# A change to a kernel

A Trainium2 kernel in raw Bass. Each change is traced through the code before it is run; then its result is given, and at the end why.

## The inputs

From the reference program:

~~~python
kernel_name = 'mk_adaln_ffn_d1_seqx_r2_d1fd78'
~~~

The reference program's inputs, by name, type and shape:

~~~text
x: float32 [8, 512, 1024]
cond_2048: float32 [8, 1024]
L0_cond_Wq: float32 [512, 512]
L0_cond_Wk: float32 [512, 512]
L0_cond_Wv: float32 [512, 512]
L0_cond_b: float32 [1]
L0_ffn_weight: int8 [1024, 1024]
L0_ffn_w_scale: float32 [1024, 1]
L0_ffn_bias: float32 [1024]
~~~

## The kernel

This version passes the check below. Parts that the changes do not touch are left out, as marked.

~~~python
from contextlib import ExitStack
import concourse.bass as bass
from concourse import mybir
ALU = mybir.AluOpType
ACT = mybir.ActivationFunctionType
AX_X = mybir.AxisListType.X
F32 = mybir.dt.float32
F32R = mybir.dt.float32r
BF16 = mybir.dt.bfloat16
F16 = mybir.dt.float16
I8 = mybir.dt.int8
I32 = mybir.dt.int32
P = 128
B, C, T = 8, 512, 1024
H, DH = 16, 32
GH = P // DH
G = H // GH
STEPS = B * G
CT = C // P
TT = T // P
N = 512
QH = T // N
NEG = -1e30
LIFT = 2.0 ** 33
EPS = 1e-07
MAGIC = 1.5 * 2.0 ** 23
ROW_BIAS = 3 * DH
ROW_MAX = ROW_BIAS + 2
ROWS = ROW_MAX + 2
UNITS = QH * TT * GH
MAXES = GH * TT * QH
ROWMAXES = GH * TT // 2
NEGS = 2
BANKS = 3
SUMMED = TT - 2
RING = 8
MAX_SLOT = 12
PRODUCTS = (1, 1, 0, 1,  0, 1, 0, 1,  2, 1, 2, 1,  1, 1, 1, 1,  1, 0, 1, 1,  1, 1, 0, 0,  0, 1, 1, 1,  1, 1, 1, 1,
            1, 1, 1, 1,  1, 1, 1, 1,  1, 1, 2, 1,  1, 2, 1, 2,  1, 1, 2, 1,  2, 1, 1, 1,  1, 1, 1, 1,  1, 1, 1, 1)
assert sum(PRODUCTS) == MAXES
def wait(eng, sem, value):
    if not isinstance(value, int) or value > 0:
        eng.wait_ge(sem, value)
def max_products(s, par, t, main, ahead):
    if t >= MAX_SLOT:
        first = sum(PRODUCTS[MAX_SLOT:t])
        return [(s + 1, 1 - par, first + k) for k in range(PRODUCTS[t])] if ahead else []
    first = MAXES - sum(PRODUCTS[t:MAX_SLOT])
    return [(s, par, first + k) for k in range(PRODUCTS[t])] if main else []
def uses_before(n, per_step, s, each=1):
    if n >= BANKS:
        return each * per_step * s + each * (n - BANKS + 1)
    return each * per_step * (s - 1) + each * (max(k for k in range(per_step) if k % BANKS == n) + 1)
def project(nc, x, mask, wqT, wkT, wvT, qk_d, v_d, bias_d, cond_b, fw, wT, ws_rep, fb_rep, w_scale, f_bias):
    QHI, QLO, KHI, KLO = range(4)
    with ExitStack() as ctx:
        sb = lambda name, shape, dt: ctx.enter_context(nc.sbuf_tensor(name, shape, dt))
        sem = lambda name: ctx.enter_context(nc.semaphore(name))
        w_raw = sb("w_raw", [P, CT, C], F32)
        w_hi = sb("w_hi", [P, 3, CT, C], F32R)
        w_lo = sb("w_lo", [P, 3, CT, C], F32R)
        x_raw = sb("x_raw", [P, CT, T], F32)
        x_hi = sb("x_hi", [P, 2, CT, T], F32R)
        x_lo = sb("x_lo", [P, 2, CT, T], F32R)
        mask_rep = sb("mask_rep", [P, 2, T], F32)
        k_scaled = sb("k_scaled", [P, 2, N], F32)
        part_hi = sb("part_hi", [P, 2, T], F32R)
        part_lo = sb("part_lo", [P, 2, T], F32R)
        v_out = sb("v_out", [P, 2, C], F32)
        m8 = sb("m8", [B, T], F32)
        b8 = sb("b8", [B, 1], F32)
        bias8 = sb("bias8", [B, T], F32)
        bias_hi = sb("bias_hi", [B, T], F32R)
        bias_lo = m8[:, :].bitcast(F32R)
        banks = [ctx.enter_context(nc.psum_tensor(f"proj{i}", [P, N], F32)) for i in range(8)]
        w_loaded = sem("w_loaded")
        w_hi_done = sem("w_hi_done")
        w_lo_done = sem("w_lo_done")
        x_loaded = sem("x_loaded")
        mask_loaded = [sem(f"mask_loaded{i}") for i in range(2)]
        x_hi_done = sem("x_hi_done")
        x_lo_done = sem("x_lo_done")
        proj_done = sem("proj_done")
# ... lines 84 to 86 left out
        k_hi_done = sem("k_hi_done")
        k_lo_done = sem("k_lo_done")
        v_done = sem("v_done")
        part_stored = [sem(f"part_stored{i}") for i in range(2)]
        v_stored = [sem(f"v_stored{i}") for i in range(2)]
        small_loaded = sem("small_loaded")
        bias_a = sem("bias_a")
        bias_b = sem("bias_b")
        bias_c = sem("bias_c")
        bias_hi_done = sem("bias_hi_done")
        bias_lo_done = sem("bias_lo_done")
        bias_stored = sem("bias_stored")
# ... lines 99 to 102 left out
        weights = [wqT, wkT, wvT]
        GROUPS = 3 * TT
        STAGES = 2 * CT
        block = ctx.enter_context(nc.Block())
        def each_pair(eng, body):
            for b in range(2):
                body(b, b)
            with eng.Fori(1, B // 2) as pair:
                for par in range(2):
                    body(2 * pair + par, par)
        @block.sync
        def _(sp):
            sp.dma_start(m8[:, :], mask[:, :]).then_inc(small_loaded, 16)
            sp.dma_start(b8[:, :], cond_b.rearrange("(o n) -> o n", o=1).to_broadcast([B, 1])).then_inc(small_loaded, 16)
            for w in range(3):
                wait(sp, w_lo_done, w)
                sp.dma_start(w_raw[:, :, :], weights[w].rearrange("(a p) o -> p a o", p=P)).then_inc(w_loaded, 16)
                if w == 0:
                    sp.dma_start(x_raw[:, :, :], x[0:C, :].rearrange("(a p) t -> p a t", p=P)).then_inc(x_loaded, 16)
                    sp.dma_start(mask_rep[:, 0, :], mask[0:1, :].to_broadcast([P, T])).then_inc(mask_loaded[0], 16)
            sp.wait_ge(w_lo_done, 3)
            sp.dma_start(w8_words, wT.rearrange("(a p) n -> p a n", p=P)).then_inc(fw_loaded, 16)
            sp.dma_start(ws_rep[:, :], w_scale.rearrange("n o -> o n").to_broadcast([P, T])).then_inc(fw_loaded, 16)
            sp.dma_start(fb_rep[:, :], f_bias.rearrange("(o n) -> o n", o=1).to_broadcast([P, T])).then_inc(fw_loaded, 16)
            sp.wait_ge(bias_hi_done, 1)
            sp.wait_ge(bias_lo_done, 1)
            for g in range(G):
                for part, rows in ((0, bias_hi), (1, bias_lo)):
                    sp.dma_start(bias_d[part].rearrange("(b g) t -> g b t", g=G)[g], rows[:, :].bitcast(F32)).then_inc(bias_stored, 16)
            def batch(b, par, last=False):
                if not last:
                    sp.wait_ge(x_lo_done, CT * (b + 1))
                    sp.wait_ge(x_hi_done, CT * (b + 1))
                    sp.dma_start(x_raw[:, :, :], x[bass.ds((b + 1) * C, C), :].rearrange("(a p) t -> p a t", p=P)).then_inc(x_loaded, 16)
                    wait(sp, k_scaled_done, TT * b)
                    sp.dma_start(mask_rep[:, 1 - par, :], mask[bass.ds(b + 1, 1), :].to_broadcast([P, T])).then_inc(mask_loaded[1 - par], 16)
                for e in range(STAGES):
                    kind, g = divmod(e, CT)
                    done_hi, done_lo = ((q_hi_done, q_lo_done), (k_hi_done, k_lo_done))[kind]
                    sp.wait_ge(done_hi, TT * b + 2 * g + 2)
                    sp.wait_ge(done_lo, TT * b + 2 * g + 2)
                    rows = bass.ds((b * G + g) * P, P)
                    sp.dma_start(qk_d[2 * kind][rows, :], part_hi[:, e % 2, :].bitcast(F32)).then_inc(part_stored[e % 2], 16)
                    sp.dma_start(qk_d[2 * kind + 1][rows, :], part_lo[:, e % 2, :].bitcast(F32)).then_inc(part_stored[e % 2], 16)
                for tt in range(TT):
                    sp.wait_ge(v_done, TT * b + tt + 1)
                    sp.dma_start(v_d[bass.ds(b * G, G), :, tt, :].rearrange("g p o -> p g o"),
                                 v_out[:, tt % 2, :].rearrange("p (g o) -> p g o", g=G)).then_inc(v_stored[tt % 2], 16)
            for b in range(2):
                batch(b, b)
            with sp.Fori(1, B // 2 - 1) as pair:
                for par in range(2):
                    batch(2 * pair + par, par)
            batch(B - 2, 0)
            batch(B - 1, 1, last=True)
            sp.wait_ge(bias_stored, 16 * 2 * G)
            for i in range(2):
                sp.wait_ge(part_stored[i], 32 * B * STAGES // 2)
                sp.wait_ge(v_stored[i], 16 * B * TT // 2)
        @block.tensor
        def _(pe):
            def batch(b, par):
                for n in range(GROUPS):
                    kind, i = divmod(n, TT)
                    if isinstance(b, int) and b == 0 and i == 0:
                        pe.wait_ge(w_hi_done, kind + 1)
                        pe.wait_ge(w_lo_done, kind + 1)
                    if n == 0:
                        pe.wait_ge(x_hi_done, CT * (b + 1))
                        pe.wait_ge(x_lo_done, CT * (b + 1))
                    if kind == 0:
                        wait(pe, v_done, TT * (b - 1) + i + 1)
                    elif kind == 1:
                        pe.wait_ge(q_lo_done, TT * b + i + 1)
                    else:
                        pe.wait_ge(k_scaled_done, TT * b + i + 1)
                    terms = [(a, wp, xp) for a in range(CT) for wp, xp in ((w_hi, x_hi), (w_hi, x_lo), (w_lo, x_hi))]
                    for k, (a, wp, xp) in enumerate(terms):
                        if kind < 2:
                            g, th = divmod(i, 2)
                            lhsT = wp[:, kind, a, g * P:(g + 1) * P]
                            rhs = xp[:, par, a, th * N:(th + 1) * N]
                        else:
                            lhsT = xp[:, par, a, i * P:(i + 1) * P]
                            rhs = wp[:, kind, a, :]
                        mm = pe.matmul(banks[i][:, :], lhsT, rhs, start=(k == 0), stop=(k == len(terms) - 1))
                    mm.then_inc(proj_done, 1)
            each_pair(pe, batch)
        @block.scalar
        def _(act):
            def split_x(b, par):
                act.wait_ge(x_loaded, 16 * (b + 1))
                for a in range(CT):
                    if a == 0:
                        wait(act, proj_done, GROUPS * (b - 1))
                    nc.scalar.activation(x_hi[:, par, a, :], x_raw[:, a, :], ACT.Copy).then_inc(x_hi_done, 1)
            for w in range(3):
                act.wait_ge(w_loaded, 16 * (w + 1))
                nc.scalar.activation(w_hi[:, w, :, :], w_raw[:, :, :], ACT.Copy).then_inc(w_hi_done, 1)
                if w == 0:
                    split_x(0, 0)
            act.wait_ge(bias_c, 2)
            nc.scalar.activation(bias_hi[:, :], bias8[:, :], ACT.Copy).then_inc(bias_hi_done, 1)
            def batch(b, par, last=False):
                for n in range(GROUPS):
                    kind, i = divmod(n, TT)
                    g, th = divmod(i, 2)
                    half = slice(th * N, (th + 1) * N)
                    if kind < 2:
                        slot = (kind * CT + g) % 2
                        if th == 0:
                            wait(act, part_stored[slot], 32 * (b * STAGES // 2 + (kind * CT + g) // 2))
                    if kind == 0:
                        act.wait_ge(proj_done, GROUPS * b + n + 1)
                        nc.scalar.activation(part_hi[:, slot, half], banks[i][:, :], ACT.Copy).then_inc(q_hi_done, 1)
                    elif kind == 1:
                        act.wait_ge(k_scaled_done, TT * b + i + 1)
                        nc.scalar.activation(part_hi[:, slot, half], k_scaled[:, i % 2, :], ACT.Copy).then_inc(k_hi_done, 1)
                    else:
                        act.wait_ge(proj_done, GROUPS * b + n + 1)
                        wait(act, v_stored[i % 2], 16 * (b * TT // 2 + i // 2))
                        nc.scalar.activation(v_out[:, i % 2, :], banks[i][:, :], ACT.Copy).then_inc(v_done, 1)
                    if n == TT - 1 and not last:
                        split_x(b + 1, 1 - par)
            for b in range(2):
                batch(b, b)
            with act.Fori(1, B // 2 - 1) as pair:
                for par in range(2):
                    batch(2 * pair + par, par)
            batch(B - 2, 0)
            batch(B - 1, 1, last=True)
        @block.vector
        def _(dve):
            for w in range(3):
                dve.wait_ge(w_hi_done, w + 1)
                nc.vector.tensor_tensor(w_lo[:, w, :, :], w_raw[:, :, :], w_hi[:, w, :, :].bitcast(F32),
                                        ALU.subtract).then_inc(w_lo_done, 1)
                if w == 0:
                    dve.wait_ge(small_loaded, 32)
                    nc.vector.tensor_scalar(bias8[:, :], m8[:, :], -1.0, 1.0, ALU.mult, ALU.add).then_inc(bias_a, 1)
                    dve.wait_ge(bias_a, 1)
                    nc.vector.tensor_scalar(m8[:, :], m8[:, :], b8[:, 0:1], None, ALU.mult).then_inc(bias_b, 1)
                    dve.wait_ge(bias_b, 1)
                    nc.vector.scalar_tensor_tensor(bias8[:, :], bias8[:, :], NEG, m8[:, :],
                                                   ALU.mult, ALU.add).then_inc(bias_c, 1)
                    dve.wait_ge(bias_c, 1)
                    nc.vector.tensor_scalar(bias8[:, :], bias8[:, :], 1.0 / LIFT, None, ALU.mult).then_inc(bias_c, 1)
            dve.wait_ge(bias_hi_done, 1)
            nc.vector.tensor_tensor(bias_lo[:, :], bias8[:, :], bias_hi[:, :].bitcast(F32),
                                    ALU.subtract).then_inc(bias_lo_done, 1)
            dve.wait_ge(fw_loaded, 48)
            nc.vector.tensor_copy(fw[:, :, :], w8).then_inc(fw_done, 1)
            def batch(b, par):
                for i in range(TT):
                    g, th = divmod(i, 2)
                    dve.wait_ge(q_hi_done, TT * b + i + 1)
                    nc.vector.tensor_tensor(part_lo[:, g % 2, th * N:(th + 1) * N], banks[i][:, :],
                                            part_hi[:, g % 2, th * N:(th + 1) * N].bitcast(F32),
                                            ALU.subtract).then_inc(q_lo_done, 1)
                for i in range(TT):
                    th = i % 2
                    if i == 0:
                        dve.wait_ge(mask_loaded[par], 16 * (b // 2 + 1) if isinstance(b, int) else 8 * (b - par) + 16)
                    dve.wait_ge(proj_done, GROUPS * b + TT + i + 1)
                    wait(dve, k_lo_done, TT * b + i - 1)
                    nc.vector.scalar_tensor_tensor(k_scaled[:, i % 2, :], banks[i][:, :], float(DH) ** -0.5,
                                                   mask_rep[:, par, th * N:(th + 1) * N],
                                                   ALU.mult, ALU.mult).then_inc(k_scaled_done, 1)
            each_pair(dve, batch)
        @block.gpsimd
        def _(pool):
            def split_x(b, par):
                for a in range(CT):
                    pool.wait_ge(x_hi_done, CT * b + a + 1)
                    nc.gpsimd.tensor_tensor(x_lo[:, par, a, :], x_raw[:, a, :], x_hi[:, par, a, :].bitcast(F32),
                                            ALU.subtract).then_inc(x_lo_done, 1)
            split_x(0, 0)
            def batch(b, par, last=False):
                if not last:
                    split_x(b + 1, 1 - par)
                for i in range(TT):
                    g, th = divmod(i, 2)
                    pool.wait_ge(k_hi_done, TT * b + i + 1)
                    nc.gpsimd.tensor_tensor(part_lo[:, g % 2, th * N:(th + 1) * N], k_scaled[:, i % 2, :],
                                            part_hi[:, g % 2, th * N:(th + 1) * N].bitcast(F32),
                                            ALU.subtract).then_inc(k_lo_done, 1)
            for b in range(2):
                batch(b, b)
            with pool.Fori(1, B // 2 - 1) as pair:
                for par in range(2):
                    batch(2 * pair + par, par)
            batch(B - 2, 0)
            batch(B - 1, 1, last=True)
def attend(nc, x, qk_d, v_d, bias_d, recip_d, fw, ws_rep, fb_rep, out):
    with ExitStack() as ctx:
        sb = lambda name, shape, dt: ctx.enter_context(nc.sbuf_tensor(name, shape, dt))
        psum = lambda name: ctx.enter_context(nc.psum_tensor(name, [P, N], F32))
        sem = lambda name: ctx.enter_context(nc.semaphore(name))
        q_stack = [sb(f"q_stack{i}", [P, QH, GH, N], F32R) for i in range(2)]
        k_stack = [sb(f"k_stack{i}", [P, GH, T], F32R) for i in range(2)]
        v_in = sb("v_in", [P, 2, TT, P], F32)
        probs = sb("probs", [P, RING, GH, N], F32)
        acc = sb("acc", [P, QH, GH, N], F32)
# ... lines 306 to 329 left out
        misc16 = misc[:, :].bitcast(BF16)
        const_set = sem("const_set")
        zeroed = sem("zeroed")
        k_loaded = [sem(f"k_loaded{i}") for i in range(2)]
        q1_loaded = [sem(f"q1_loaded{i}") for i in range(2)]
        q2_loaded = [sem(f"q2_loaded{i}") for i in range(2)]
        v_loaded = [sem(f"v_loaded{i}") for i in range(2)]
        res_loaded = sem("res_loaded")
        max_rows = [sem(f"max_rows{i}") for i in range(2)]
# ... lines 339 to 369 left out
        ADDS = SUMMED - 1
        LOADS_K = 16 * 5
        LOADS_Q = 16 * 3
        MAX_ROWS = 16 * 2
        block = ctx.enter_context(nc.Block())
        def all_steps(eng, body):
            body(-1, 1, main=False, prev=False)
            body(0, 0, prev=False)
            body(1, 1)
            body(2, 0)
            with eng.Fori(1, STEPS // 2 - 1) as pair:
                body(2 * pair + 1, 1)
                body(2 * pair + 2, 0)
            body(STEPS - 1, 1, ahead=False)
            body(STEPS, 0, main=False, ahead=False)
        def uses(s, par):
            return (s - par) // 2 + 1
        @block.sync
        def _(sp):
            def load_q(s, par, half, loaded):
                rows = lambda part: qk_d[part][bass.ds(s * P, P), half * N:(half + 1) * N].rearrange("(h r) t -> r h t", h=GH)
                for k, part in enumerate((0, 0, 1)):
                    sp.dma_start(q_stack[par][k * DH:(k + 1) * DH, half, :, :].bitcast(F32), rows(part)).then_inc(loaded[par], 16)
            def load_k(s, par):
                rows = lambda part: qk_d[part][bass.ds(s * P, P), :].rearrange("(h r) t -> r h t", h=GH)
                for k, part in enumerate((2, 3, 2)):
                    sp.dma_start(k_stack[par][k * DH:(k + 1) * DH, :, :].bitcast(F32), rows(part)).then_inc(k_loaded[par], 16)
                for part in range(2):
                    row = bias_d[part][bass.ds(s, 1), :].rearrange("o (h t) -> o h t", h=1).to_broadcast([1, GH, T])
                    sp.dma_start(k_stack[par][ROW_BIAS + part:ROW_BIAS + part + 1, :, :].bitcast(F32), row).then_inc(k_loaded[par], 16)
            def store_max(par, chunk):
                for part, rows in ((0, max_hi), (1, max_lo)):
                    dst = q_stack[par][ROW_MAX + part:ROW_MAX + part + 1, chunk, :, :]
                    sp.dma_start(dst.bitcast(F32), rows[:, chunk, :].bitcast(F32)).then_inc(max_rows[chunk], 16)
            def gather_sums(s, half):
                sp.wait_ge(sums_out, 2 * s + half + 1)
                sp.dma_start(recips[:, half, :], sums[0:P:DH, half, :]).then_inc(sums_gathered, 16)
            def spread_recips(s, half):
                sp.wait_ge(recip_done, 2 * s + half + 1)
                sp.dma_start(recip_d[half].rearrange("h (j c) -> (h j) c", j=DH), recips[:, half, :]).then_inc(recip_stored, 16)
                sp.wait_ge(recip_stored, 16 * (2 * s + half + 1))
                sp.dma_start(sums[:, half, :], recip_d[half].rearrange("h (o q) -> h o q", o=1).to_broadcast([GH, DH, N])).then_inc(recip_spread[half], 16)
            sp.wait_ge(const_set, 9)
            load_q(0, 0, 0, q1_loaded)
            load_k(0, 0)
            load_q(0, 0, 1, q2_loaded)
            sp.dma_start(v_in[:, 0, :, :], v_d[0]).then_inc(v_loaded[0], 16)
            load_q(1, 1, 0, q1_loaded)
            def step(s, par, prev=True, main=True, ahead=True):
                if main and ahead:
                    wait(sp, score_done, UNITS * s)
                    load_k(s + 1, 1 - par)
                    load_q(s + 1, 1 - par, 1, q2_loaded)
                    wait(sp, pv_done, QH * TT * s)
                    sp.dma_start(v_in[:, 1 - par, :, :], v_d[bass.ds(s + 1, 1)].rearrange("o p a c -> (o p) a c")).then_inc(v_loaded[1 - par], 16)
                if prev:
                    wait(sp, out_stored, 32 * (s - 1))
                    sp.dma_start(res[:, :], x[bass.ds((s - 1) * P, P), :]).then_inc(res_loaded, 16)
                if prev:
                    gather_sums(s - 1, 1)
# ... lines 430 to 433 left out
                    store_max(par, 1)
                if main and not (isinstance(s, int) and s + 2 >= STEPS):
                    sp.wait_ge(score_done, UNITS * s + UNITS // 2)
                    load_q(s + 2, par, 0, q1_loaded)
                if prev:
                    for half in range(2):
                        sp.wait_ge(res_done, 2 * (s - 1) + half + 1)
# ... lines 441 to 463 left out
        def _(pe):
# ... lines 465 to 471 left out
            def row_max(s, par, m):
                i, half = divmod(m, 2)
                chunk, h, qt = i // ROWMAXES, i // GH % GH, i % GH
                if m == 0:
                    pe.wait_ge(k_loaded[par], LOADS_K * uses(s, par))
                    pe.wait_ge(q1_loaded[par], LOADS_Q * uses(s, par))
                if m == MAXES // 2:
                    pe.wait_ge(q2_loaded[par], LOADS_Q * uses(s, par))
                wait(pe, neg_half_done, uses_before(m, MAXES, s, NEGS))
                pe.matmul(rowmax[m % BANKS][:, :], q_stack[par][0:ROW_MAX, chunk, h, qt * P:(qt + 1) * P],
                               k_stack[par][0:ROW_MAX, h, half * N:(half + 1) * N], start=True, stop=True).then_inc(rowmax_done, 1)
# ... lines 483 to 504 left out
            def turn_max(s, chunk):
                pe.wait_ge(neg_max_done, 2 * s + chunk + 1)
                pe.transpose(misc[0:ROWMAXES, 0:P], neg_max[:, chunk, :], ident[:, :]).then_inc(maxT_done, 1)
# ... lines 508 to 514 left out
            def step(s, par, prev=True, main=True, ahead=True):
                for t in range(UNITS):
# ... lines 517 to 562 left out
                    if t == 55 and ahead:
                        wait(pe, sums_out, 2 * s + 1)
                        turn_max(s + 1, 0)
                    for product in products[1:]:
                        row_max(*product)
            pe.wait_ge(const_set, 9)
            all_steps(pe, step)
        @block.scalar
        def _(act):
            def exps(s, t):
                half, kt, h = t // (TT * GH), t // GH % TT, t % GH
                if h == 0:
                    wait(act, pv_done, QH * TT * s + t // GH - RING + 1)
                    before = 2 * s + half
                    if kt < SUMMED:
                        wait(act, acc_done, ADDS * (before - 1) + max(kt, 1))
                    elif kt == SUMMED:
                        wait(act, sum_done, before)
                    else:
                        wait(act, pair_done, GH * before)
                act.wait_ge(score_done, UNITS * s + t + 1)
                nc.scalar.activation(probs[:, kt, h, :], score[t % BANKS][:, :], ACT.Exp).then_inc(exp_done, 1)
            def high_max(s, chunk):
                act.wait_ge(maxT_done, 2 * s + chunk + 1)
                wait(act, max_rows[chunk], MAX_ROWS * s)
                nc.scalar.activation(max_hi[:, chunk, :], misc[0:ROWMAXES, 0:P], ACT.Copy).then_inc(max_hi_done, 1)
# ... lines 589 to 592 left out
            def take_sums(s, half):
                act.wait_ge(sum_done, 2 * s + half + 1)
                nc.scalar.activation(sums[:, half, :], misc[:, :], ACT.Copy).then_inc(sums_out, 1)
# ... lines 596 to 609 left out
            def step(s, par, prev=True, main=True, ahead=True):
                for t in range(UNITS):
                    if main:
                        exps(s, t)
                    if t == 4 and prev:
                        take_y(s - 1, 1)
                    if t == 11 and prev:
                        take_sums(s - 1, 1)
                    if t == 17 and main:
                        high_max(s, 1)
                    if t in (27, 29) and prev:
                        round_rows(s - 1, (t - 27) // 2)
                    if t in (31, 33) and prev:
                        make_ints(s - 1, (t - 31) // 2)
                    if t == 36 and main:
                        take_y(s, 0)
                    if t in (37, 38) and prev:
                        take_qT(s - 1, t - 37)
                    if t == 53 and main:
                        take_sums(s, 0)
                    if t == 56 and ahead:
                        high_max(s + 1, 0)
            act.wait_ge(const_set, 9)
            all_steps(act, step)
        @block.vector
        def _(dve):
            for stack in q_stack:
                nc.vector.memset(stack[ROW_BIAS:P, :, :, :].bitcast(F32), LIFT).then_inc(const_set, 1)
            for stack in k_stack:
                nc.vector.memset(stack[ROW_BIAS:P, :, :].bitcast(F32), 1.0).then_inc(const_set, 1)
            nc.vector.memset(ones[:, :], 1.0).then_inc(const_set, 1)
            nc.vector.memset(magic[:, 0:1], MAGIC).then_inc(const_set, 1)
            nc.vector.memset(magic[:, 1:2], -MAGIC).then_inc(const_set, 1)
            def reduce(s, m):
                chunk, i, half = m // (MAXES // 2), m // QH % ROWMAXES, m % QH
                dve.wait_ge(rowmax_done, MAXES * s + m + 1)
                nc.vector.tensor_reduce(neg_half[:, chunk, i, half:half + 1], rowmax[m % BANKS][:, :],
                                        AX_X, ALU.max, negate=True).then_inc(neg_half_done, NEGS)
            def join_halves(s, chunk):
                dve.wait_ge(neg_half_done, NEGS * MAXES * s + NEGS * (chunk + 1) * MAXES // 2)
                nc.vector.tensor_tensor(neg_max[:, chunk, :], neg_half[:, chunk, :, 0], neg_half[:, chunk, :, 1],
                                        ALU.min).then_inc(neg_max_done, 1)
            def low_max(s, chunk):
                dve.wait_ge(max_hi_done, 2 * s + chunk + 1)
                nc.vector.tensor_tensor(max_lo[:, chunk, :], misc[0:ROWMAXES, 0:P],
                                        max_hi[:, chunk, :].bitcast(F32), ALU.subtract).then_inc(max_lo_done, 1)
            def recip(s, half):
                dve.wait_ge(sums_gathered, 16 * (2 * s + half + 1))
                nc.vector.reciprocal(recips[:, half, :], recips[:, half, :]).then_inc(recip_done, 1)
# ... lines 659 to 685 left out
            def step(s, par, prev=True, main=True, ahead=True):
                for t in range(UNITS):
                    if t in PAIRS_1 and prev:
                        add_pair(s - 1, 1, PAIRS_1.index(t))
                    if t == 18 and main:
                        low_max(s, 1)
                    if t == 14 and prev:
                        recip(s - 1, 1)
                    if t == 22 and prev:
                        normalise(s - 1, 1)
                    if t == 23 and prev:
                        scales(s - 1)
                    if t in PAIRS_0 and main:
                        add_pair(s, 0, PAIRS_0.index(t))
                    if t == 43 and prev:
                        scale_product(s - 1, 0)
                    if t == 48 and prev:
                        scale_product(s - 1, 1)
                    if t == 57 and ahead:
                        low_max(s + 1, 0)
                    if t == 58 and main:
                        recip(s, 0)
                    if t == 16 and prev:
                        normalise(s - 1, 0)
                    for own, _, m in max_products(s, par, t, main, ahead):
                        reduce(own, m)
                        if m % (MAXES // 2) == MAXES // 2 - 1:
                            join_halves(own, m // (MAXES // 2))
            all_steps(dve, step)
        @block.gpsimd
        def _(pool):
            for eye in (ident, ident16):
                nc.gpsimd.memset(eye[:, :], 0.0).then_inc(zeroed, 1)
            for k, eye in enumerate((ident, ident16)):
                pool.wait_ge(zeroed, 2)
                nc.gpsimd.affine_select(out=eye[:, :], in_=eye[:, :], compare_op=ALU.not_equal, fill=1.0, base=0,
                                        pattern=[[-1, P]], channel_multiplier=1).then_inc(const_set, 1)
            def add(s, half, k):
                unit = half * TT + k
                pool.wait_ge(exp_done, UNITS * s + GH * (unit + 1))
                if k == 1:
                    wait(pool, sum_done, 2 * (s - 1) + half + 1)
                    first = probs[:, 0, :, :]
                else:
                    pool.wait_ge(acc_done, ADDS * (2 * s + half) + k - 1)
                    first = acc[:, half, :, :]
                nc.gpsimd.tensor_tensor(acc[:, half, :, :], first, probs[:, k, :, :], ALU.add).then_inc(acc_done, 1)
            def finish(s, half):
                cols = slice(half * N, (half + 1) * N)
                pool.wait_ge(prod_done, 2 * s + half + 1)
                nc.gpsimd.tensor_tensor(half16[:, half, :], prod[:, half, :], fb_rep[:, cols], ALU.add).then_inc(half_done, 1)
                pool.wait_ge(half_done, 2 * s + half + 1)
                pool.wait_ge(res_loaded, 16 * (s + 1))
                nc.gpsimd.tensor_tensor(res[:, cols], res[:, cols], half16[:, half, :], ALU.add).then_inc(res_done, 1)
            def step(s, par, prev=True, main=True, ahead=True):
                if main:
                    for k in range(1, SUMMED):
                        add(s, 0, k)
                    for k in (1, 2):
                        add(s, 1, k)
                if prev:
                    for half in range(2):
                        finish(s - 1, half)
                if main:
                    for k in range(3, SUMMED):
                        add(s, 1, k)
            all_steps(pool, step)
def program(nc, x, mask, wqT, wkT, wvT, cond_b, wT, w_scale, f_bias, out):
    x = x.rearrange("b c t -> (b c) t")
    out = out.rearrange("b c t -> (b c) t")
    qk_d = [nc.dram_tensor(f"qk_part{i}", [B * C, T], F32, kind="Internal").ap() for i in range(4)]
    v_d = nc.dram_tensor("v_steps", [STEPS, P, TT, P], F32, kind="Internal").ap()
    bias_d = [nc.dram_tensor(f"bias_part{i}", [STEPS, T], F32, kind="Internal").ap() for i in range(2)]
    recip_d = nc.dram_tensor("recips_by_head", [QH, GH, N], F32, kind="Internal").ap()
    with ExitStack() as ctx:
        fw = ctx.enter_context(nc.sbuf_tensor("fw", [P, TT, T], BF16))
        ws_rep = ctx.enter_context(nc.sbuf_tensor("ws_rep", [P, T], F32))
        fb_rep = ctx.enter_context(nc.sbuf_tensor("fb_rep", [P, T], F32))
        project(nc, x, mask, wqT, wkT, wvT, qk_d, v_d, bias_d, cond_b, fw, wT, ws_rep, fb_rep, w_scale, f_bias)
        attend(nc, x, qk_d, v_d, bias_d, recip_d, fw, ws_rep, fb_rep, out)
def kernel(x, cond_2048, L0_cond_Wq, L0_cond_Wk, L0_cond_Wv, L0_cond_b, L0_ffn_weight, L0_ffn_w_scale, L0_ffn_bias):
    import numpy as np
    import concourse.bacc as bacc
    from concourse.bass_utils import run_bass_kernel_spmd
    nc = bacc.Bacc("TRN2", target_bir_lowering=False, num_devices=1)
    laid_out = {
        "x": x, "mask": cond_2048,
        "wqT": np.asarray(L0_cond_Wq).T, "wkT": np.asarray(L0_cond_Wk).T, "wvT": np.asarray(L0_cond_Wv).T,
        "cond_b": L0_cond_b, "wT": np.ascontiguousarray(np.asarray(L0_ffn_weight).T).view(np.int32),
        "w_scale": L0_ffn_w_scale, "f_bias": L0_ffn_bias,
    }
    arrays, aps = {}, []
    for name, a in laid_out.items():
        a = np.ascontiguousarray(a)
        arrays[name] = a
        aps.append(nc.dram_tensor(name, a.shape, mybir.dt.from_np(a.dtype), kind="ExternalInput").ap())
    aps.append(nc.dram_tensor("out", (B, C, T), F32, kind="ExternalOutput").ap())
    program(nc, *aps)
    r = run_bass_kernel_spmd(nc, [arrays], core_ids=[0])
    return r.results[0]["out"]
~~~

## The check

Each version is built for the chip and then run in the instruction-level simulator with its race detector on. The run must end, and the outputs must be finite and agree with the reference within bounds. A version can fail by a data race, a semaphore race, a deadlock, NaN or inf, wrong values, a read of memory that it has not written, or a refusal by the build. The simulator fills memory that was never written with NaN and refuses most reads of bytes that still belong to an earlier tile.

## Change 1, to the kernel above

~~~diff
--- before.py
+++ after.py
@@ -51,7 +51,22 @@
     if n >= BANKS:
         return each * per_step * s + each * (n - BANKS + 1)
     return each * per_step * (s - 1) + each * (max(k for k in range(per_step) if k % BANKS == n) + 1)
-def project(nc, x, mask, wqT, wkT, wvT, qk_d, v_d, bias_d, cond_b, fw, wT, ws_rep, fb_rep, w_scale, f_bias):
+def load_q(sp, qk_d, q_stack, s, par, half, loaded):
+    for k, part in enumerate((0, 0, 1)):
+        rows = qk_d[part][bass.ds(s * P, P), half * N:(half + 1) * N].rearrange("(h r) t -> r h t", h=GH)
+        sp.dma_start(q_stack[par][k * DH:(k + 1) * DH, half, :, :].bitcast(F32), rows).then_inc(loaded[par], 16)
+def load_k(sp, qk_d, bias_d, k_stack, s, par, loaded):
+    for k, part in enumerate((2, 3, 2)):
+        rows = qk_d[part][bass.ds(s * P, P), :].rearrange("(h r) t -> r h t", h=GH)
+        sp.dma_start(k_stack[par][k * DH:(k + 1) * DH, :, :].bitcast(F32), rows).then_inc(loaded[par], 16)
+    for part in range(2):
+        row = bias_d[part][bass.ds(s, 1), :].rearrange("o (h t) -> o h t", h=1).to_broadcast([1, GH, T])
+        sp.dma_start(k_stack[par][ROW_BIAS + part:ROW_BIAS + part + 1, :, :].bitcast(F32), row).then_inc(loaded[par], 16)
+def set_rows(nc, q_stack, k_stack, stack_set):
+    nc.gpsimd.memset(q_stack[:, :, :, :].bitcast(F32), LIFT).then_inc(stack_set, 1)
+    nc.gpsimd.memset(k_stack[:, :, :].bitcast(F32), 1.0).then_inc(stack_set, 1)
+def project(nc, x, mask, wqT, wkT, wvT, qk_d, v_d, bias_d, cond_b, fw, wT, ws_rep, fb_rep, w_scale, f_bias,
+            q_stack, k_stack, stack_set, k_loaded, q1_loaded, q2_loaded):
     QHI, QLO, KHI, KLO = range(4)
     with ExitStack() as ctx:
         sb = lambda name, shape, dt: ctx.enter_context(nc.sbuf_tensor(name, shape, dt))
@@ -60,8 +75,8 @@
         w_hi = sb("w_hi", [P, 3, CT, C], F32R)
         w_lo = sb("w_lo", [P, 3, CT, C], F32R)
         x_raw = sb("x_raw", [P, CT, T], F32)
-        x_hi = sb("x_hi", [P, 2, CT, T], F32R)
-        x_lo = sb("x_lo", [P, 2, CT, T], F32R)
+        x_hi = [stack[:, :, :].rearrange("p h t -> p (h t)").rearrange("p (a t) -> p a t", a=CT) for stack in k_stack]
+        x_lo = [stack[:, :, :, :].rearrange("p a h n -> p (a h n)").rearrange("p (a t) -> p a t", a=CT) for stack in q_stack]
         mask_rep = sb("mask_rep", [P, 2, T], F32)
         k_scaled = sb("k_scaled", [P, 2, N], F32)
         part_hi = sb("part_hi", [P, 2, T], F32R)
@@ -73,6 +88,8 @@
         bias_hi = sb("bias_hi", [B, T], F32R)
         bias_lo = m8[:, :].bitcast(F32R)
         banks = [ctx.enter_context(nc.psum_tensor(f"proj{i}", [P, N], F32)) for i in range(8)]
+        w0_loaded = [sem(f"w0_loaded{a}") for a in range(CT)]
+        x0_loaded = [sem(f"x0_loaded{a}") for a in range(CT)]
         w_loaded = sem("w_loaded")
         w_hi_done = sem("w_hi_done")
         w_lo_done = sem("w_lo_done")
@@ -112,15 +129,16 @@
                     body(2 * pair + par, par)
         @block.sync
         def _(sp):
+            for a in range(CT):
+                sp.dma_start(w_raw[:, a, :], weights[0][a * P:(a + 1) * P, :]).then_inc(w0_loaded[a], 16)
+                sp.dma_start(x_raw[:, a, :], x[a * P:(a + 1) * P, :]).then_inc(x0_loaded[a], 16)
             sp.dma_start(m8[:, :], mask[:, :]).then_inc(small_loaded, 16)
             sp.dma_start(b8[:, :], cond_b.rearrange("(o n) -> o n", o=1).to_broadcast([B, 1])).then_inc(small_loaded, 16)
-            for w in range(3):
-                wait(sp, w_lo_done, w)
+            sp.dma_start(mask_rep[:, 0, :], mask[0:1, :].to_broadcast([P, T])).then_inc(mask_loaded[0], 16)
+            for w in (1, 2):
+                sp.wait_ge(w_lo_done, CT + w - 1)
                 sp.dma_start(w_raw[:, :, :], weights[w].rearrange("(a p) o -> p a o", p=P)).then_inc(w_loaded, 16)
-                if w == 0:
-                    sp.dma_start(x_raw[:, :, :], x[0:C, :].rearrange("(a p) t -> p a t", p=P)).then_inc(x_loaded, 16)
-                    sp.dma_start(mask_rep[:, 0, :], mask[0:1, :].to_broadcast([P, T])).then_inc(mask_loaded[0], 16)
-            sp.wait_ge(w_lo_done, 3)
+            sp.wait_ge(w_lo_done, CT + 2)
             sp.dma_start(w8_words, wT.rearrange("(a p) n -> p a n", p=P)).then_inc(fw_loaded, 16)
             sp.dma_start(ws_rep[:, :], w_scale.rearrange("n o -> o n").to_broadcast([P, T])).then_inc(fw_loaded, 16)
             sp.dma_start(fb_rep[:, :], f_bias.rearrange("(o n) -> o n", o=1).to_broadcast([P, T])).then_inc(fw_loaded, 16)
@@ -154,19 +172,48 @@
                 for par in range(2):
                     batch(2 * pair + par, par)
             batch(B - 2, 0)
+            sp.wait_ge(bias_stored, 16 * 2 * G)
+            for i in range(2):
+                sp.wait_ge(part_stored[i], 32 * (B - 1) * STAGES // 2)
+            sp.wait_ge(stack_set, 2)
+            load_q(sp, qk_d, q_stack, 0, 0, 0, q1_loaded)
+            load_k(sp, qk_d, bias_d, k_stack, 0, 0, k_loaded)
+            load_q(sp, qk_d, q_stack, 0, 0, 1, q2_loaded)
             batch(B - 1, 1, last=True)
-            sp.wait_ge(bias_stored, 16 * 2 * G)
             for i in range(2):
                 sp.wait_ge(part_stored[i], 32 * B * STAGES // 2)
                 sp.wait_ge(v_stored[i], 16 * B * TT // 2)
         @block.tensor
         def _(pe):
+            def product(par, kind, i, k):
+                a, term = divmod(k, 3)
+                wp, xp = ((w_hi, x_hi), (w_hi, x_lo), (w_lo, x_hi))[term]
+                if kind < 2:
+                    g, th = divmod(i, 2)
+                    lhsT = wp[:, kind, a, g * P:(g + 1) * P]
+                    rhs = xp[par][:, a, th * N:(th + 1) * N]
+                else:
+                    lhsT = xp[par][:, a, i * P:(i + 1) * P]
+                    rhs = wp[:, kind, a, :]
+                return pe.matmul(banks[i][:, :], lhsT, rhs, start=(k == 0), stop=(k == 3 * CT - 1))
             def batch(b, par):
-                for n in range(GROUPS):
+                first = isinstance(b, int) and b == 0
+                if first:
+                    for a in range(CT):
+                        pe.wait_ge(w_hi_done, a + 1)
+                        pe.wait_ge(x_hi_done, a + 1)
+                        pe.wait_ge(w_lo_done, a + 1)
+                        pe.wait_ge(x_lo_done, a + 1)
+                        for i in range(TT):
+                            for k in range(3 * a, 3 * a + 3):
+                                mm = product(par, 0, i, k)
+                            if a == CT - 1:
+                                mm.then_inc(proj_done, 1)
+                for n in range(TT if first else 0, GROUPS):
                     kind, i = divmod(n, TT)
-                    if isinstance(b, int) and b == 0 and i == 0:
-                        pe.wait_ge(w_hi_done, kind + 1)
-                        pe.wait_ge(w_lo_done, kind + 1)
+                    if first and i == 0:
+                        pe.wait_ge(w_hi_done, CT + kind)
+                        pe.wait_ge(w_lo_done, CT + kind)
                     if n == 0:
                         pe.wait_ge(x_hi_done, CT * (b + 1))
                         pe.wait_ge(x_lo_done, CT * (b + 1))
@@ -176,31 +223,26 @@
                         pe.wait_ge(q_lo_done, TT * b + i + 1)
                     else:
                         pe.wait_ge(k_scaled_done, TT * b + i + 1)
-                    terms = [(a, wp, xp) for a in range(CT) for wp, xp in ((w_hi, x_hi), (w_hi, x_lo), (w_lo, x_hi))]
-                    for k, (a, wp, xp) in enumerate(terms):
-                        if kind < 2:
-                            g, th = divmod(i, 2)
-                            lhsT = wp[:, kind, a, g * P:(g + 1) * P]
-                            rhs = xp[:, par, a, th * N:(th + 1) * N]
-                        else:
-                            lhsT = xp[:, par, a, i * P:(i + 1) * P]
-                            rhs = wp[:, kind, a, :]
-                        mm = pe.matmul(banks[i][:, :], lhsT, rhs, start=(k == 0), stop=(k == len(terms) - 1))
+                    for k in range(3 * CT):
+                        mm = product(par, kind, i, k)
                     mm.then_inc(proj_done, 1)
             each_pair(pe, batch)
         @block.scalar
         def _(act):
             def split_x(b, par):
-                act.wait_ge(x_loaded, 16 * (b + 1))
+                act.wait_ge(x_loaded, 16 * b)
                 for a in range(CT):
                     if a == 0:
                         wait(act, proj_done, GROUPS * (b - 1))
-                    nc.scalar.activation(x_hi[:, par, a, :], x_raw[:, a, :], ACT.Copy).then_inc(x_hi_done, 1)
-            for w in range(3):
-                act.wait_ge(w_loaded, 16 * (w + 1))
+                    nc.scalar.activation(x_hi[par][:, a, :], x_raw[:, a, :], ACT.Copy).then_inc(x_hi_done, 1)
+            for a in range(CT):
+                act.wait_ge(w0_loaded[a], 16)
+                nc.scalar.activation(w_hi[:, 0, a, :], w_raw[:, a, :], ACT.Copy).then_inc(w_hi_done, 1)
+                act.wait_ge(x0_loaded[a], 16)
+                nc.scalar.activation(x_hi[0][:, a, :], x_raw[:, a, :], ACT.Copy).then_inc(x_hi_done, 1)
+            for w in (1, 2):
+                act.wait_ge(w_loaded, 16 * w)
                 nc.scalar.activation(w_hi[:, w, :, :], w_raw[:, :, :], ACT.Copy).then_inc(w_hi_done, 1)
-                if w == 0:
-                    split_x(0, 0)
             act.wait_ge(bias_c, 2)
             nc.scalar.activation(bias_hi[:, :], bias8[:, :], ACT.Copy).then_inc(bias_hi_done, 1)
             def batch(b, par, last=False):
@@ -233,20 +275,26 @@
             batch(B - 1, 1, last=True)
         @block.vector
         def _(dve):
-            for w in range(3):
-                dve.wait_ge(w_hi_done, w + 1)
+            for a in range(CT):
+                dve.wait_ge(w_hi_done, a + 1)
+                nc.vector.tensor_tensor(w_lo[:, 0, a, :], w_raw[:, a, :], w_hi[:, 0, a, :].bitcast(F32),
+                                        ALU.subtract).then_inc(w_lo_done, 1)
+                dve.wait_ge(x_hi_done, a + 1)
+                nc.vector.tensor_tensor(x_lo[0][:, a, :], x_raw[:, a, :], x_hi[0][:, a, :].bitcast(F32),
+                                        ALU.subtract).then_inc(x_lo_done, 1)
+            for w in (1, 2):
+                dve.wait_ge(w_hi_done, CT + w)
                 nc.vector.tensor_tensor(w_lo[:, w, :, :], w_raw[:, :, :], w_hi[:, w, :, :].bitcast(F32),
                                         ALU.subtract).then_inc(w_lo_done, 1)
-                if w == 0:
-                    dve.wait_ge(small_loaded, 32)
-                    nc.vector.tensor_scalar(bias8[:, :], m8[:, :], -1.0, 1.0, ALU.mult, ALU.add).then_inc(bias_a, 1)
-                    dve.wait_ge(bias_a, 1)
-                    nc.vector.tensor_scalar(m8[:, :], m8[:, :], b8[:, 0:1], None, ALU.mult).then_inc(bias_b, 1)
-                    dve.wait_ge(bias_b, 1)
-                    nc.vector.scalar_tensor_tensor(bias8[:, :], bias8[:, :], NEG, m8[:, :],
-                                                   ALU.mult, ALU.add).then_inc(bias_c, 1)
-                    dve.wait_ge(bias_c, 1)
-                    nc.vector.tensor_scalar(bias8[:, :], bias8[:, :], 1.0 / LIFT, None, ALU.mult).then_inc(bias_c, 1)
+            dve.wait_ge(small_loaded, 32)
+            nc.vector.tensor_scalar(bias8[:, :], m8[:, :], -1.0, 1.0, ALU.mult, ALU.add).then_inc(bias_a, 1)
+            dve.wait_ge(bias_a, 1)
+            nc.vector.tensor_scalar(m8[:, :], m8[:, :], b8[:, 0:1], None, ALU.mult).then_inc(bias_b, 1)
+            dve.wait_ge(bias_b, 1)
+            nc.vector.scalar_tensor_tensor(bias8[:, :], bias8[:, :], NEG, m8[:, :],
+                                           ALU.mult, ALU.add).then_inc(bias_c, 1)
+            dve.wait_ge(bias_c, 1)
+            nc.vector.tensor_scalar(bias8[:, :], bias8[:, :], 1.0 / LIFT, None, ALU.mult).then_inc(bias_c, 1)
             dve.wait_ge(bias_hi_done, 1)
             nc.vector.tensor_tensor(bias_lo[:, :], bias8[:, :], bias_hi[:, :].bitcast(F32),
                                     ALU.subtract).then_inc(bias_lo_done, 1)
@@ -274,11 +322,13 @@
             def split_x(b, par):
                 for a in range(CT):
                     pool.wait_ge(x_hi_done, CT * b + a + 1)
-                    nc.gpsimd.tensor_tensor(x_lo[:, par, a, :], x_raw[:, a, :], x_hi[:, par, a, :].bitcast(F32),
+                    nc.gpsimd.tensor_tensor(x_lo[par][:, a, :], x_raw[:, a, :], x_hi[par][:, a, :].bitcast(F32),
                                             ALU.subtract).then_inc(x_lo_done, 1)
-            split_x(0, 0)
             def batch(b, par, last=False):
-                if not last:
+                if last:
+                    pool.wait_ge(proj_done, GROUPS * b)
+                    set_rows(nc, q_stack[0], k_stack[0], stack_set)
+                else:
                     split_x(b + 1, 1 - par)
                 for i in range(TT):
                     g, th = divmod(i, 2)
@@ -293,13 +343,11 @@
                     batch(2 * pair + par, par)
             batch(B - 2, 0)
             batch(B - 1, 1, last=True)
-def attend(nc, x, qk_d, v_d, bias_d, recip_d, fw, ws_rep, fb_rep, out):
+def attend(nc, x, qk_d, v_d, bias_d, recip_d, fw, ws_rep, fb_rep, out, q_stack, k_stack, stack_set, k_loaded, q1_loaded, q2_loaded):
     with ExitStack() as ctx:
         sb = lambda name, shape, dt: ctx.enter_context(nc.sbuf_tensor(name, shape, dt))
         psum = lambda name: ctx.enter_context(nc.psum_tensor(name, [P, N], F32))
         sem = lambda name: ctx.enter_context(nc.semaphore(name))
-        q_stack = [sb(f"q_stack{i}", [P, QH, GH, N], F32R) for i in range(2)]
-        k_stack = [sb(f"k_stack{i}", [P, GH, T], F32R) for i in range(2)]
         v_in = sb("v_in", [P, 2, TT, P], F32)
         probs = sb("probs", [P, RING, GH, N], F32)
         acc = sb("acc", [P, QH, GH, N], F32)
@@ -330,9 +378,6 @@
         misc16 = misc[:, :].bitcast(BF16)
         const_set = sem("const_set")
         zeroed = sem("zeroed")
-        k_loaded = [sem(f"k_loaded{i}") for i in range(2)]
-        q1_loaded = [sem(f"q1_loaded{i}") for i in range(2)]
-        q2_loaded = [sem(f"q2_loaded{i}") for i in range(2)]
         v_loaded = [sem(f"v_loaded{i}") for i in range(2)]
         res_loaded = sem("res_loaded")
         max_rows = [sem(f"max_rows{i}") for i in range(2)]
@@ -386,17 +431,6 @@
             return (s - par) // 2 + 1
         @block.sync
         def _(sp):
-            def load_q(s, par, half, loaded):
-                rows = lambda part: qk_d[part][bass.ds(s * P, P), half * N:(half + 1) * N].rearrange("(h r) t -> r h t", h=GH)
-                for k, part in enumerate((0, 0, 1)):
-                    sp.dma_start(q_stack[par][k * DH:(k + 1) * DH, half, :, :].bitcast(F32), rows(part)).then_inc(loaded[par], 16)
-            def load_k(s, par):
-                rows = lambda part: qk_d[part][bass.ds(s * P, P), :].rearrange("(h r) t -> r h t", h=GH)
-                for k, part in enumerate((2, 3, 2)):
-                    sp.dma_start(k_stack[par][k * DH:(k + 1) * DH, :, :].bitcast(F32), rows(part)).then_inc(k_loaded[par], 16)
-                for part in range(2):
-                    row = bias_d[part][bass.ds(s, 1), :].rearrange("o (h t) -> o h t", h=1).to_broadcast([1, GH, T])
-                    sp.dma_start(k_stack[par][ROW_BIAS + part:ROW_BIAS + part + 1, :, :].bitcast(F32), row).then_inc(k_loaded[par], 16)
             def store_max(par, chunk):
                 for part, rows in ((0, max_hi), (1, max_lo)):
                     dst = q_stack[par][ROW_MAX + part:ROW_MAX + part + 1, chunk, :, :]
@@ -409,17 +443,14 @@
                 sp.dma_start(recip_d[half].rearrange("h (j c) -> (h j) c", j=DH), recips[:, half, :]).then_inc(recip_stored, 16)
                 sp.wait_ge(recip_stored, 16 * (2 * s + half + 1))
                 sp.dma_start(sums[:, half, :], recip_d[half].rearrange("h (o q) -> h o q", o=1).to_broadcast([GH, DH, N])).then_inc(recip_spread[half], 16)
-            sp.wait_ge(const_set, 9)
-            load_q(0, 0, 0, q1_loaded)
-            load_k(0, 0)
-            load_q(0, 0, 1, q2_loaded)
             sp.dma_start(v_in[:, 0, :, :], v_d[0]).then_inc(v_loaded[0], 16)
-            load_q(1, 1, 0, q1_loaded)
+            sp.wait_ge(stack_set, 4)
+            load_q(sp, qk_d, q_stack, 1, 1, 0, q1_loaded)
             def step(s, par, prev=True, main=True, ahead=True):
                 if main and ahead:
                     wait(sp, score_done, UNITS * s)
-                    load_k(s + 1, 1 - par)
-                    load_q(s + 1, 1 - par, 1, q2_loaded)
+                    load_k(sp, qk_d, bias_d, k_stack, s + 1, 1 - par, k_loaded)
+                    load_q(sp, qk_d, q_stack, s + 1, 1 - par, 1, q2_loaded)
                     wait(sp, pv_done, QH * TT * s)
                     sp.dma_start(v_in[:, 1 - par, :, :], v_d[bass.ds(s + 1, 1)].rearrange("o p a c -> (o p) a c")).then_inc(v_loaded[1 - par], 16)
                 if prev:
@@ -434,7 +465,7 @@
                     store_max(par, 1)
                 if main and not (isinstance(s, int) and s + 2 >= STEPS):
                     sp.wait_ge(score_done, UNITS * s + UNITS // 2)
-                    load_q(s + 2, par, 0, q1_loaded)
+                    load_q(sp, qk_d, q_stack, s + 2, par, 0, q1_loaded)
                 if prev:
                     for half in range(2):
                         sp.wait_ge(res_done, 2 * (s - 1) + half + 1)
@@ -565,7 +596,7 @@
                         turn_max(s + 1, 0)
                     for product in products[1:]:
                         row_max(*product)
-            pe.wait_ge(const_set, 9)
+            pe.wait_ge(const_set, 5)
             all_steps(pe, step)
         @block.scalar
         def _(act):
@@ -629,14 +660,10 @@
                         take_sums(s, 0)
                     if t == 56 and ahead:
                         high_max(s + 1, 0)
-            act.wait_ge(const_set, 9)
+            act.wait_ge(const_set, 5)
             all_steps(act, step)
         @block.vector
         def _(dve):
-            for stack in q_stack:
-                nc.vector.memset(stack[ROW_BIAS:P, :, :, :].bitcast(F32), LIFT).then_inc(const_set, 1)
-            for stack in k_stack:
-                nc.vector.memset(stack[ROW_BIAS:P, :, :].bitcast(F32), 1.0).then_inc(const_set, 1)
             nc.vector.memset(ones[:, :], 1.0).then_inc(const_set, 1)
             nc.vector.memset(magic[:, 0:1], MAGIC).then_inc(const_set, 1)
             nc.vector.memset(magic[:, 1:2], -MAGIC).then_inc(const_set, 1)
@@ -720,6 +747,7 @@
                 pool.wait_ge(zeroed, 2)
                 nc.gpsimd.affine_select(out=eye[:, :], in_=eye[:, :], compare_op=ALU.not_equal, fill=1.0, base=0,
                                         pattern=[[-1, P]], channel_multiplier=1).then_inc(const_set, 1)
+            set_rows(nc, q_stack[1], k_stack[1], stack_set)
             def add(s, half, k):
                 unit = half * TT + k
                 pool.wait_ge(exp_done, UNITS * s + GH * (unit + 1))
@@ -761,8 +789,14 @@
         fw = ctx.enter_context(nc.sbuf_tensor("fw", [P, TT, T], BF16))
         ws_rep = ctx.enter_context(nc.sbuf_tensor("ws_rep", [P, T], F32))
         fb_rep = ctx.enter_context(nc.sbuf_tensor("fb_rep", [P, T], F32))
-        project(nc, x, mask, wqT, wkT, wvT, qk_d, v_d, bias_d, cond_b, fw, wT, ws_rep, fb_rep, w_scale, f_bias)
-        attend(nc, x, qk_d, v_d, bias_d, recip_d, fw, ws_rep, fb_rep, out)
+        q_stack = [ctx.enter_context(nc.sbuf_tensor(f"q_stack{i}", [P, QH, GH, N], F32R)) for i in range(2)]
+        k_stack = [ctx.enter_context(nc.sbuf_tensor(f"k_stack{i}", [P, GH, T], F32R)) for i in range(2)]
+        stack_set = ctx.enter_context(nc.semaphore("stack_set"))
+        k_loaded, q1_loaded, q2_loaded = ([ctx.enter_context(nc.semaphore(f"{name}{i}")) for i in range(2)]
+                                          for name in ("k_loaded", "q1_loaded", "q2_loaded"))
+        stacks = (q_stack, k_stack, stack_set, k_loaded, q1_loaded, q2_loaded)
+        project(nc, x, mask, wqT, wkT, wvT, qk_d, v_d, bias_d, cond_b, fw, wT, ws_rep, fb_rep, w_scale, f_bias, *stacks)
+        attend(nc, x, qk_d, v_d, bias_d, recip_d, fw, ws_rep, fb_rep, out, *stacks)
 def kernel(x, cond_2048, L0_cond_Wq, L0_cond_Wk, L0_cond_Wv, L0_cond_b, L0_ffn_weight, L0_ffn_w_scale, L0_ffn_bias):
     import numpy as np
     import concourse.bacc as bacc
~~~

### Trace

1. Hunks in order.
   - New `load_q`, `load_k` and `set_rows` at module level. `set_rows` makes two GpSimd memsets over a whole stack pair and adds 2 to `stack_set`.
   - `x_hi[par]` and `x_lo[par]` become views of `k_stack[par]` and `q_stack[par]`.
   - `w0_loaded[a]` and `x0_loaded[a]` are new; the first weight and first batch load in four pieces.
   - SP preloads step 0 into stack 0 between `batch(B - 2, 0)` and `batch(B - 1, 1, last=True)`.
   - PE runs the first Q projection with `a` outermost over eight banks.
   - ACT and DVE split the first pieces; DVE takes x_lo of batch 0; the bias arithmetic moves after the weights.
   - Pool drops `split_x(0, 0)` and sets stack 0 in its last batch.
   - `attend` drops its stacks, six load semaphores, four DVE memsets and step-0 loads; `const_set` goes from 9 to 5; Pool sets stack 1.
   - `program` allocates stacks and semaphores.

2. Shapes and space. `k_stack` is [128, 4, 1024], so 4096 words, viewed as (a t) with a=4, t=1024. `q_stack` is 2·4·512 = 4096 words, viewed alike. `x_hi[par][:, a, :]` is [128, 1024] with unit step, so every operand keeps partition dim 0.
   Project bytes per partition: fw 16384, ws and fb 8192, stacks 65536, w_raw 8192, w_hi and w_lo 49152, x_raw 16384, mask_rep 8192, k_scaled 4096, parts 16384, v_out 4096, m8, bias8 and bias_hi 12288, b8 4: 208900. The old x_hi plus x_lo were also 65536, so the sum did not move, and it lies below about 208 KiB. In `attend` the stacks only move outward.

3. First weights. SP loads pieces 0..3 on separate semaphores, each waited at 16. ACT makes `w_hi_done` 1..4 and `x_hi_done` 1..4; DVE follows with `w_lo_done` and `x_lo_done` 1..4. DVE's reads of `w_raw` and `x_raw` follow ACT's, which waited for the loads.
   For w=1 SP waits `CT + w - 1` = 4, so all pieces have been read by both engines before `w_raw` is overwritten. ACT waits `w_loaded` 16 and makes `w_hi_done` 5; DVE waits `CT + w` = 5 and makes `w_lo_done` 5. For w=2 the values are 5, 32, 6, 6. SP then waits 6 before `w8_words`. The counts agree.

4. Does the moved bias block make a cycle? ACT makes `w_hi_done` 6, then waits `bias_c` 2. DVE waits for 6, makes the last w_lo, then runs bias on `small_loaded` 32, issued by SP earlier. ACT makes bias_hi, DVE bias_lo, and SP, which has issued the fw loads, passes both waits. No engine waits on a later one. The DVE reads of bias8 and m8 keep their `bias_a`, `bias_b`, `bias_c` waits.

5. Two producers for `x_lo_done`: could Pool's increment for batch 1 satisfy PE's wait for 4? Pool's `split_x(1, 1)` waits `x_hi_done` 5. ACT gives 5 only after `x_loaded` 16, which SP's batch 0 issues after `x_lo_done` reaches 4. The first Pool increment is therefore ordered after DVE's last one.
   `x_loaded` is now `16 * b`: b=1 needs 16, the first such load; b=7 needs 112, the seventh.

6. First PE loop. For a=0, k=0..2 on each of banks 0..7, start at k=0; a=1 runs k=3..5; a=3 runs k=9..11 with stop at 11. Are eight open accumulation groups harmful? The Trainium skill's PSUM page clears written-bits only in the bank that a starting matmul writes; each group owns a [128, 512] fp32 bank of 2 KiB, and there are eight banks. The starts touch nothing else.
   `proj_done` reaches 1..8 in order of i at a=3. The second loop starts at n=8: kind 1 waits `w_hi_done` and `w_lo_done` 5, kind 2 waits 6, and `q_lo_done` and `k_scaled_done` waits remain. The skipped kind-0 `v_done` wait had values -7..0 for b=0, so it ordered nothing.

7. Double buffer reuse. `split_x(2, 0)` on ACT waits `proj_done` 24, all of batch 0, before it writes stack 0; Pool's x_lo follows `x_hi_done` 9. A middle batch b=4 waits 72, batches 0..2 done. DVE's read of `x_hi[0]` in batch 0 precedes `x_lo_done`, which PE waited on. Same protection as the index `par` requires.

8. Stack 0 memset during batch 7. Batch 7 uses par 1. Batch 6 is the last user of stack 0; Pool waits `proj_done` 24·7 = 168, which is batch 6's last group. PE had waited `x_hi_done` and `x_lo_done` 28, so ACT's and Pool's writes are also behind it. Nothing later writes stack 0 as x, since `split_x(7, 1)` targets stack 1 and the last batch skips `split_x`.

9. Preload by SP. After batch 6 it waits `bias_stored` 128 (8 DMAs), `part_stored[i]` 32·7·8//2 = 896 (four stages, two DMAs of 16, seven batches) and `stack_set` 2. Every `bias_stored` and `part_stored` increment needed has been issued. Is there a hang? Pool needs only 168 of `proj_done`, fed by batch 6 work on PE, ACT, DVE and Pool; none of that waits for SP's batch 7 stores. ACT in batch 7 may stall on `part_stored`, but Pool's memsets do not depend on it.
   The loads read qk_d rows 0..127, written by batch 0 and covered by 896; batch 7 stores hit rows 3584 and up. No DRAM overlap.

10. Counts in `attend`. `q1_loaded[0]` gets 48, `k_loaded[0]` 80, `q2_loaded[0]` 48; PE waits `LOADS_Q * uses(0, 0)` = 48 and 80. The six semaphores are allocated in `program`, so they survive the end of `project`. Loads still in flight there touch only stacks and outer semaphores, not freed tiles.

11. Constant rows. Rows 96..127 of q hold LIFT and of k hold 1.0; loads cover q 0..95 and k 0..97. Rows 98 and 99 of q come from `store_max`. Who orders the memset before PE now that 9 is 5? Remaining increments are ones, two magic columns and two identities: 5. For stack 0, memset, `stack_set` 2, SP, load semaphore, PE. For stack 1, SP waits 4 before `load_q(1, 1, 0)` and before all stack-1 traffic, and PE waits `q1_loaded[1]` and `k_loaded[1]`. Both chains close.

12. Stack 1 memset in `attend` against x of batch 7: SP left `project` only after all `v_stored`, hence `v_done` 64, hence `proj_done` 192; Pool starts `attend` behind the block's end, the same boundary that protects every reused tile. The parts of `step` left out on SP, PE and elsewhere are not altered by the diff.

13. Weighing: no count disagrees and no alias is left unordered. The riskiest new access is the memset of stack 0 under the running last batch, closed by `pool.wait_ge(proj_done, GROUPS * b)`, with the preload closed by `sp.wait_ge(stack_set, 2)`. The version is expected to pass; the residual risk is in how semaphores and DMAs carry across the block's end.

Verdict before the run: it passes the check (chance of passing: 84 in 100).

### Result

The version passed the check.

## Why change 1 passed

A near version failed with a data race:

~~~text
RaceCondition: Serialization hazard (Pool instruction with Q7 core 6 writing SBUF partitions 96-111 then Pool instruction with Q7 core 0 writing SBUF partitions 96-111): the earlier instruction is Pool instruction #89 and engine Pool is only synchronized with Pool instructions through #87 when the current instruction issues; two Q7 cores both reading, or both writing, the same 16 SBUF partitions at the same time can corrupt data and hang the Pool engine (seen on trn2 hardware). Make the Pool engine wait for the earlier instruction's completion before it issues the current one.
Earlier instruction:
[cut]
~~~

From that version to this one:

~~~diff
--- before.py
+++ after.py
@@ -64,6 +64,6 @@
         sp.dma_start(k_stack[par][ROW_BIAS + part:ROW_BIAS + part + 1, :, :].bitcast(F32), row).then_inc(loaded[par], 16)
 def set_rows(nc, q_stack, k_stack, stack_set):
-    nc.gpsimd.memset(q_stack[ROW_BIAS:P, :, :, :].bitcast(F32), LIFT).then_inc(stack_set, 1)
-    nc.gpsimd.memset(k_stack[ROW_BIAS:P, :, :].bitcast(F32), 1.0).then_inc(stack_set, 1)
+    nc.gpsimd.memset(q_stack[:, :, :, :].bitcast(F32), LIFT).then_inc(stack_set, 1)
+    nc.gpsimd.memset(k_stack[:, :, :].bitcast(F32), 1.0).then_inc(stack_set, 1)
 def project(nc, x, mask, wqT, wkT, wvT, qk_d, v_d, bias_d, cond_b, fw, wT, ws_rep, fb_rep, w_scale, f_bias,
             q_stack, k_stack, stack_set, k_loaded, q1_loaded, q2_loaded):
~~~

The change moves the constant fills of the stacks from DVE to Pool and runs them with no Pool wait for the completion of the neighbouring Pool instructions; `pool.wait_ge(proj_done, GROUPS * b)` waits for PE. The place that could break is the start partition in `set_rows`.

The near version filled `q_stack[ROW_BIAS:P, :, :, :]` and `k_stack[ROW_BIAS:P, :, :]`. `ROW_BIAS` is 96, and the Q7 cores are counted from the operand's start partition, so core 0 writes partitions 96-111 there. In a Pool instruction starting at partition 0 those partitions belong to core 6. The message names exactly that pair: core 6 writing 96-111, then core 0 writing 96-111, with Pool synchronized only through #87 when #89 is the earlier instruction. Which source line #89 is, the message as printed does not say; likely it is a neighbour starting at partition 0, such as the `affine_select` over `eye[:, :]` just before `set_rows` in `attend`, or a Pool `tensor_tensor` before it in `project`.

The passing version fills `q_stack[:, :, :, :]` and `k_stack[:, :, :]`. Both start at partition 0, so core k keeps partitions 16k to 16k+15 in these fills and in their neighbours. The rule comes from the message. The wider fill also covers rows that later loads overwrite; `sp.wait_ge(stack_set, 2)` and `sp.wait_ge(stack_set, 4)` put it before them.

On a chip. No chip run of this version is shown, and a pass in the simulator leaves that open.

The trace in hindsight. The forecast was right. The outcome was reached without the deciding cause: no step asks which Q7 core writes which partitions, though step 1 notes "two GpSimd memsets over a whole stack pair", which is the very thing that keeps the version clean. Steps 8, 9 and 11 close the real ordering risks of the moved fills against x reuse and the preload: 24·7 = 168, 896, and 5 remaining `const_set` increments recount correctly.

Step 13 calls the memset under the running last batch the riskiest access; the near run shows the start partition was a risk it did not weigh. The doubt about semaphores and DMAs crossing the block's end is settled for the simulator only. Step 12 rested partly on left-out parts of `step`.

To carry over. When a fill moves to Pool beside other Pool instructions with no wait for their completion between them, compare the start partitions of the operands: a slice starting at partition 96 gives partitions 96-111 to core 0, where a full tile gives them to core 6.
